# A change to a kernel

A Trainium2 kernel in Tile for eight cores. Each change is traced through the code before it is run; then its result is given, and at the end why.

## The inputs

From the reference program:

~~~python
kernel_name = 'mk_adj_resnorm_d4_adj_r2_1aa055'
~~~

The reference program's inputs, by name, type and shape, before any split over the cores:

~~~text
x: bfloat16 [8, 1024, 128]
adj: bfloat16 [8, 1024, 1024]
nodemask: bfloat16 [8, 1024]
L0_gnn_Wq: bfloat16 [128, 128]
L0_gnn_Wk: bfloat16 [128, 128]
L0_gnn_Wv: bfloat16 [128, 128]
L0_gnn_Wo: bfloat16 [128, 128]
L0_gnn_bo: bfloat16 [128]
L1_gnn_W_w: bfloat16 [128, 128]
L1_gnn_W_b: bfloat16 [128]
L1_gnn_a_w: bfloat16 [256]
L1_gnn_a_b: bfloat16 [1]
L2_gnn_W: bfloat16 [128, 128]
L2_gnn_bW: bfloat16 [128]
L2_gnn_wai: bfloat16 [1, 128]
L2_gnn_bai: bfloat16 [1]
L2_gnn_waj: bfloat16 [1, 128]
L2_gnn_baj: bfloat16 [1]
L3_gnn_W: bfloat16 [128, 128]
L3_gnn_b: bfloat16 [128]
~~~

## The kernel

This version passes the check below. Lines that stand in the diff are not repeated here, as marked.

~~~python
# ... lines 1 to 6 stand in the diff
ACT = mybir.ActivationFunctionType
OP = mybir.AluOpType
PSUM = bass.MemoryType.PSUM
EPS = 1e-5
def input_shard_spec():
    ax = ("core_a", "core_b", "hbm")
    return {
        "x": (ax, None, None),
        "adj": (ax, None, None),
        "nodemask": (ax, None),
    }
def kernel(tc, ins, outs):
    nc = tc.nc
    out = outs[0]
    NB = 8
    pe, dve, act, pool = nc.tensor, nc.vector, nc.scalar, nc.gpsimd
    QBS = [(0, 1), (1, 2), (3, 2), (5, 2), (7, 1)]
    with contextlib.ExitStack() as es:
        cst = es.enter_context(tc.tile_pool(name="cst", bufs=1))
# ... lines 26 to 33 stand in the diff
        ms.enter_context(tc.manual_schedule())
        x_nat = big.tile([128, NB, 128], BF, name="x_nat")
        nc.sync.dma_start(x_nat[:], ins["x"][0, :, :].rearrange("(p b) f -> p b f", b=NB))
        wn = [big.tile([128, 128], BF, name=f"wn{i}") for i in range(7)]
        wnames = ["L0_gnn_Wq", "L0_gnn_Wk", "L0_gnn_Wv", "L0_gnn_Wo", "L1_gnn_W_w", "L2_gnn_W", "L3_gnn_W"]
        act.dma_start(wn[1][:], ins[wnames[1]][:, :])
        act.dma_start(wn[0][:], ins[wnames[0]][:, :])
# ... lines 41 to 46 stand in the diff
            t = big.tile([128, nb, 1024], BF, name=f"an{b0}")
            nc.sync.dma_start(t[:], av[:, b0:b0 + nb, :])
            for i in range(nb):
                an[b0 + i] = t[:, i, :]
        nc.sync.dma_start(wn[2][:], ins[wnames[2]][:, :])
        for b0, nb in [(1, 2), (3, 2), (5, 3)]:
            t = big.tile([128, nb, 1024], BF, name=f"an{b0}")
            nc.sync.dma_start(t[:], av[:, b0:b0 + nb, :])
            for i in range(nb):
                an[b0 + i] = t[:, i, :]
        for i in range(3, 7):
            nc.sync.dma_start(wn[i][:], ins[wnames[i]][:, :])
        cols = cst.tile([128, 8], BF, name="cols")
        nc.sync.dma_start(cols[:, 0:1], ins["L1_gnn_a_w"][128:256].unsqueeze(1))
        nc.sync.dma_start(cols[:, 1:2], ins["L2_gnn_wai"][0, :].unsqueeze(1))
        nc.sync.dma_start(cols[:, 2:3], ins["L2_gnn_waj"][0, :].unsqueeze(1))
        nc.sync.dma_start(cols[:, 3:4], ins["L2_gnn_bW"][:].unsqueeze(1))
        nc.sync.dma_start(cols[:, 4:5], ins["L2_gnn_bai"][:].partition_broadcast(128))
        nc.sync.dma_start(cols[:, 5:6], ins["L2_gnn_baj"][:].partition_broadcast(128))
# ... lines 66 to 71 stand in the diff
        dve.memset(ones1[:], 1.0)
        epst = cst.tile([128, 2], F32, name="epst")
        dve.memset(epst[:, 0:1], EPS)
        dve.memset(epst[:, 1:2], 1.0 + 1e-8)
        hmb = cst.tile([128, 8, 128], BF, name="hmb")
        hm = cst.tile([128, 8], F32, name="hm")
        dve.memset(hm[:], 1.0)
        pool.affine_select(out=hm[:], in_=hm[:], pattern=[[-16, 8]], compare_op=OP.is_ge, fill=0.0, base=0, channel_multiplier=1)
        pool.affine_select(out=hm[:], in_=hm[:], pattern=[[16, 8]], compare_op=OP.is_ge, fill=0.0, base=15, channel_multiplier=-1)
        dve.tensor_copy(hmb[:], hm[:].unsqueeze(2).to_broadcast([128, 8, 128]))
        xT = [big.tile([128, 512], BF, name=f"xT{i}") for i in range(2)]
        wT = [big.tile([128, 132], BF, name=f"wT{i}") for i in range(7)]
        wqk = big.tile([128, 2, 128], BF, name="wqk")
        kT = [big.tile([128, 512], BF, name=f"kT{i}") for i in range(2)]
        qm = [big.tile([128, 8, 128 * nb], BF, name=f"qm{i}") for i, (b0, nb) in enumerate(QBS)]
        vp = [big.tile([128, 4, 8, 17], BF, name=f"vp{i}") for i in range(2)]
# ... lines 88 to 99 stand in the diff
            return xT[b // 4][:, (b % 4) * 128:(b % 4 + 1) * 128]
        def kTb(b):
            return kT[b // 4][:, (b % 4) * 128:(b % 4 + 1) * 128]
        psS = tc.alloc_tile_pool(name="psS", bufs=3, space=PSUM)
        pw = psM.tile([128, 2, 128], BF, name="pw", tag="m")
        tr(pw[:, 0, :], wn[1][:])
        tr(pw[:, 1, :], wn[0][:])
        px0 = psA.tile([128, 4, 128], BF, name="px0", tag="acc")
# ... lines 108 to 125 stand in the diff
            for c in range(8):
                tr(pt[:, c, :], an[b][:, c:1024:8])
            yield
            dst = AT[:, :, b * 128:(b + 1) * 128]
            dve.tensor_copy(dst, pt[:])
            dve.tensor_scalar(WT[:, :, b * 128:(b + 1) * 128], dst, 1e-6, None, op0=OP.add)
            pool.tensor_scalar(MT[:, :, b * 128:(b + 1) * 128], dst, 0.0, None, op0=OP.is_gt)
            yield
        def q_block(qi):
            b0, nb = QBS[qi]
            pq = psM.tile([128, 256], F32, name="pq", tag="m")
            for i in range(nb):
                pe.matmul(pq[:, i * 128:(i + 1) * 128], lhsT=wqk[:, 1, :], rhs=xTb(b0 + i), start=True, stop=True)
            yield
            qs = wk.tile([128, 256], BF, name="qs", tag="qs")
            dve.tensor_copy(qs[:, 0:128 * nb], pq[:, 0:128 * nb])
            for h in range(8):
                dve.tensor_scalar(qm[qi][:, h, :], qs[:, 0:128 * nb], hm[:, h:h + 1], None, op0=OP.mult)
            yield
        def k_half1():
            pk = psM.tile([128, 512], F32, name="pk", tag="m")
            pe.matmul(pk[:], lhsT=wqk[:, 0, :], rhs=xT[1][:], start=True, stop=True)
            dve.tensor_copy(kT[1][:], pk[:])
            yield
        def v_half(hf):
            if hf == 0:
                pw = psM.tile([128, 128], BF, name="pw", tag="m")
                tr(pw[:], wn[2][:])
                dve.tensor_copy(wT[2][:, 0:128], pw[:])
                yield
            pool.memset(vp[hf][:, :, :, 16:17], 1.0)
            pv = psM.tile([128, 4, 128], F32, name="pv", tag="m")
            for b in range(4):
                pe.matmul(pv[:, b, :], lhsT=xT[hf][:, b * 128:(b + 1) * 128], rhs=wT[2][:, 0:128], start=True, stop=True)
            dve.tensor_copy(vp[hf][:, :, :, 0:16], pv[:].rearrange("p b (h d) -> p b h d", d=16))
            yield
        wai_bc = cst.tile([128, 128], BF, name="wai_bc")
        bw_bc = cst.tile([128, 128], BF, name="bw_bc")
# ... lines 164 to 223 stand in the diff
        def post0(qi, acc):
            b0, nb = QBS[qi]
            bs = slice(b0, b0 + nb)
            r = sm.tile([128, 2, 8], F32, name="r", tag="r")
            dve.reciprocal(r[:, 0:nb, :], acc[:, 0:nb, :, 16])
            at = wk.tile([128, 2, 8, 16], BF, name="at", tag="at")
            dve.tensor_tensor(
                out=at[:, 0:nb].rearrange("p a h d -> p (a h) d"), in0=acc[:, 0:nb, :, 0:16].rearrange("p a h d -> p (a h) d"),
                in1=r[:, 0:nb].rearrange("p a h -> p (a h)").unsqueeze(2).to_broadcast([128, nb * 8, 16]), op=OP.mult)
            yield
            pt2 = psM.tile([128, 2, 128], BF, name="pt2", tag="m")
            for i in range(nb):
                tr(pt2[:, i, :], at[:, i, :, :].rearrange("p h d -> p (h d)"))
            atT = wk.tile([128, 2, 128], BF, name="atT", tag="atT")
            dve.tensor_copy(atT[:, 0:nb], pt2[:, 0:nb])
# ... lines 239 to 246 stand in the diff
                tr(pt3[:, i, :], y1[:, b0 + i, :])
            yT = wk.tile([128, 2, 128], BF, name="yT", tag="yT")
            dve.tensor_copy(yT[:, 0:nb], pt3[:, 0:nb])
            mv = sm.tile([128, 2, 2], F32, name="mv", tag="mv")
            for i in range(nb):
                dve.bn_stats(out=st1[:, b0 + i, :], in_=y1[:, b0 + i, :])
            for i in range(nb):
                dve.bn_aggr(out=mv[:, i, :], in_=st1[:, b0 + i, :])
# ... lines 255 to 261 stand in the diff
                dve.tensor_copy(hs[:, bs, :], ph[:, 0:nb])
                src = hs[:, bs, :]
            else:
                src = ph
            yield
            for i in range(nb):
                act.activation(ef[:, b0 + i:b0 + i + 1], src[:, i, 128:129], ACT.Exp, scale=rs1[:, b0 + i:b0 + i + 1])
            yield
            for i in range(nb):
                b = b0 + i
                dve.tensor_scalar(g1[:, b, 0:128], src[:, i, 0:128], rs1[:, b:b + 1], ef[:, b:b + 1], op0=OP.mult, op1=OP.mult)
            pool.tensor_copy(g1[:, bs, 128], ef[:, bs])
# ... lines 274 to 280 stand in the diff
                yield from g
        units = []
        for qi, (b0, nb) in enumerate(QBS):
            for kt in range(8):
                for g in range(nb):
                    units.append((qi, b0, nb, kt, g))
        NU = len(units)
        sc, pt_, accs = {}, {}, {}
        def emit_qk(u):
            qi, b0, nb, kt, g = units[u]
            nh = 8 // nb
            s = psS.tile([128, nh, 128 * nb], F32, name="s", tag="s")
            for w in range(2):
                hh = nh // 2
                pe.matmul(s[:, hh * w:hh * (w + 1), :], lhsT=kTb(kt), rhs=qm[qi][:, g * nh + hh * w:g * nh + hh * (w + 1), :], start=True, stop=True)
            sc[u] = s
        def emit_exp(u):
            qi, b0, nb, kt, g = units[u]
            nh = 8 // nb
# ... lines 300 to 311 stand in the diff
        def emit_av(u):
            qi, b0, nb, kt, g = units[u]
            nh = 8 // nb
            if kt == 0 and g == 0:
                accs[qi] = psA.tile([128, 2, 8, 17], F32, name="acc", tag="acc")
            acc = accs[qi]
            p = pt_.pop(u)
            for hh in range(nh):
                for i in range(nb):
                    pe.matmul(
# ... lines 322 to 339 stand in the diff
                    next(bg[0])
# ... lines 341 to 350 stand in the diff
                emit_exp(u)
            if u + 2 < NU:
                emit_qk(u + 2)
# ... lines 354 to 363 stand in the diff
                qi, b0, nb, kt, g = units[ua]
# ... lines 365 to 454 stand in the diff
        ss3 = cst.tile([128, NB], F32, name="ss3")
        rs3 = cst.tile([128, NB], F32, name="rs3")
# ... lines 457 to 523 stand in the diff
~~~

## The check

Each version is built for the chip and then run in the instruction-level simulator with its race detector on. The run must end, and the outputs must be finite and agree with the reference within bounds. A version can fail by a data race, a semaphore race, a deadlock, NaN or inf, wrong values, a read of memory that it has not written, or a refusal by the build. The simulator fills memory that was never written with NaN and refuses most reads of bytes that still belong to an earlier tile. Tile gives a tile its slot at its first write; tiles of one tag take their slots in the order in which the code first writes them, while other ready work may be reordered; a deadlock over slots is found when the kernel is built.

## Change 1, to the kernel above

~~~diff
--- before.py
+++ after.py
@@ -1,6 +1,7 @@
 import contextlib
 import concourse.bass as bass
 from concourse import mybir
+from concourse.libnrt import PhysicalAddress, get_dma_mask_from_physical, logical_to_physical_core_id
 from concourse.masks import make_identity
 BF = mybir.dt.bfloat16
 F32 = mybir.dt.float32
@@ -26,8 +27,8 @@
         big = es.enter_context(tc.tile_pool(name="big", bufs=1))
         wk = es.enter_context(tc.tile_pool(name="wk", bufs=2))
         sm = es.enter_context(tc.tile_pool(name="sm", bufs=4))
-        ep = es.enter_context(tc.tile_pool(name="ep", bufs=6))
-        pp = es.enter_context(tc.tile_pool(name="pp", bufs=6))
+        ep = es.enter_context(tc.tile_pool(name="ep", bufs=8))
+        pp = es.enter_context(tc.tile_pool(name="pp", bufs=8))
         psM = es.enter_context(tc.tile_pool(name="psM", bufs=1, space=PSUM))
         psA = es.enter_context(tc.tile_pool(name="psA", bufs=1, space=PSUM))
         ms = contextlib.ExitStack()
@@ -41,6 +42,8 @@
         act.preload_act_table_set("natural_log_exp_and_others")
         ident = cst.tile([128, 128], BF, name="ident")
         make_identity(nc, ident[:])
+        cen = cst.tile([128, 128], BF, name="cen")
+        pool.tensor_scalar(cen[:], ident[:], 1.0 / 128.0, None, op0=OP.subtract)
         av = ins["adj"][0, :, :].rearrange("(p b) j -> p b j", b=NB)
         an = [None] * NB
         for b0, nb in [(0, 1)]:
@@ -66,6 +69,7 @@
         rows = cst.tile([1, 4, 128], BF, name="rows")
         for i, n in enumerate(["L0_gnn_bo", "L1_gnn_W_b", "L2_gnn_bW", "L3_gnn_b"]):
             nc.sync.dma_start(rows[:, i, :], ins[n][:].unsqueeze(0))
+        pid = nc.sync.partition_id()
         nmask = cst.tile([128, NB], BF, name="nmask")
         nc.sync.dma_start(nmask[:], ins["nodemask"][0, :].rearrange("(p b) -> p b", b=NB))
         ones1 = cst.tile([1, 128], BF, name="ones1")
@@ -88,12 +92,13 @@
         AT = big.tile([128, NB, 1024], BF, name="AT")
         WT = big.tile([128, NB, 1024], BF, name="WT")
         MT = big.tile([128, NB, 1024], BF, name="MT")
-        xb = big.tile([128, NB, 128], F32, name="xb")
         hs = big.tile([128, NB, 129], F32, name="hs")
         y1 = big.tile([128, NB, 128], BF, name="y1")
         x1b = big.tile([128, NB, 128], F32, name="x1b")
         g1 = big.tile([128, NB, 130], BF, name="g1")
-        bias_bc = cst.tile([128, 4, 128], F32, name="bias_bc")
+        bias_bc = cst.tile([128, 2, 128], F32, name="bias_bc")
+        wTa = big.tile([128, 4, 132], BF, name="wTa")
+        rowc = cst.tile([1, 3, 132], BF, name="rowc")
         def tr(ps_ap, in_ap):
             pe.transpose(ps_ap, in_ap, ident[:])
         def xTb(b):
@@ -108,18 +113,22 @@
         for b in range(4):
             tr(px0[:, b, :], x_nat[:, b, :])
         dve.tensor_copy(wqk[:], pw[:])
-        act.copy(xT[0][:], px0[:].rearrange("p b f -> p (b f)"))
+        dve.tensor_copy(xT[0][:, 0:128], px0[:, 0, :])
+        act.copy(xT[0][:, 128:512], px0[:, 1:4, :].rearrange("p b f -> p (b f)"))
+        pq = psM.tile([128, 128], F32, name="pq", tag="m")
+        pe.matmul(pq[:], lhsT=wqk[:, 1, :], rhs=xTb(0), start=True, stop=True)
+        pk = psS.tile([128, 512], F32, name="pk", tag="s")
+        pe.matmul(pk[:, 0:128], lhsT=wqk[:, 0, :], rhs=xTb(0), start=True, stop=True)
+        qs0 = wk.tile([128, 256], BF, name="qs0", tag="qs")
+        dve.tensor_copy(qs0[:, 0:128], pq[:])
+        act.copy(kT[0][:, 0:128], pk[:, 0:128])
+        for h in range(2):
+            dve.tensor_tensor(out=qm[0][:, 4 * h:4 * h + 4, :], in0=hmb[:, 4 * h:4 * h + 4, :], in1=qs0[:, 0:128].unsqueeze(1).to_broadcast([128, 4, 128]), op=OP.mult)
+        pe.matmul(pk[:, 128:512], lhsT=wqk[:, 0, :], rhs=xT[0][:, 128:512], start=True, stop=True)
+        act.copy(kT[0][:, 128:512], pk[:, 128:512])
         px1 = psS.tile([128, 4, 128], BF, name="px1", tag="s")
         for b in range(4):
             tr(px1[:, b, :], x_nat[:, 4 + b, :])
-        pq = psM.tile([128, 128], F32, name="pq", tag="m")
-        pe.matmul(pq[:], lhsT=wqk[:, 1, :], rhs=xTb(0), start=True, stop=True)
-        pk = psA.tile([128, 512], F32, name="pk", tag="acc")
-        pe.matmul(pk[:], lhsT=wqk[:, 0, :], rhs=xT[0][:], start=True, stop=True)
-        qs0 = wk.tile([128, 256], BF, name="qs0", tag="qs")
-        dve.tensor_copy(qs0[:, 0:128], pq[:])
-        act.copy(kT[0][:], pk[:])
-        dve.tensor_tensor(out=qm[0][:], in0=hmb[:], in1=qs0[:, 0:128].unsqueeze(1).to_broadcast([128, 8, 128]), op=OP.mult)
         dve.tensor_copy(xT[1][:], px1[:].rearrange("p b f -> p (b f)"))
         def at_block(b):
             pt = psM.tile([128, 8, 128], BF, name="pt", tag="m")
@@ -164,60 +173,46 @@
         wsum = cst.tile([128, 1], BF, name="wsum")
         va = cst.tile([128, 128], BF, name="va")
         cab = cst.tile([128, 2], F32, name="cab")
-        wms = cst.tile([128, 4], F32, name="wms")
-        def center_rows(dst, src, mcol):
-            dve.tensor_reduce(out=mcol, in_=src, axis=mybir.AxisListType.X, op=OP.add)
-            dve.tensor_scalar(mcol, mcol, 1.0 / 128.0, None, op0=OP.mult)
-            dve.tensor_scalar(dst, src, mcol, None, op0=OP.subtract)
-        def weights():
-            pb = psM.tile([128, 4, 128], F32, name="pb", tag="m")
-            pe.matmul(pb[:], lhsT=ones1[:], rhs=rows[:], start=True, stop=True)
-            yield
-            bsum = cst.tile([128, 4], F32, name="bsum")
-            for i in range(2):
-                center_rows(bias_bc[:, i, :], pb[:, i, :], bsum[:, i:i + 1])
-            dve.tensor_copy(bias_bc[:, 3, :], pb[:, 3, :])
-            dve.tensor_copy(zrow[:, 0:128], pb[0:1, 2, :])
-            yield
-            xs = cst.tile([128, NB], F32, name="xs")
-            dve.tensor_reduce(out=xs[:], in_=x_nat[:], axis=mybir.AxisListType.X, op=OP.add)
-            dve.tensor_scalar(xs[:], xs[:], 1.0 / 128.0, None, op0=OP.mult)
-            for b in range(NB):
-                pool.tensor_tensor(out=xb[:, b, :], in0=x_nat[:, b, :], in1=bias_bc[:, 0, :], op=OP.add)
-            for b in range(NB):
-                pool.tensor_scalar(xb[:, b, :], xb[:, b, :], xs[:, b:b + 1], None, op0=OP.subtract)
-            yield
-            pw2 = psM.tile([128, 4, 128], BF, name="pw2", tag="m")
+        def weights_a():
+            rsum = cst.tile([1, 3], F32, name="rsum")
+            dve.tensor_reduce(out=rsum[:], in_=rows[:, 0:3, :], axis=mybir.AxisListType.X, op=OP.add)
+            pool.tensor_scalar(rsum[:], rsum[:], 1.0 / 128.0, None, op0=OP.mult)
+            pool.memset(rowc[:], 0.0)
+            for i in range(3):
+                pool.tensor_scalar(rowc[:, i, 0:128], rows[:, i, :], rsum[:, i:i + 1], None, op0=OP.subtract)
+            yield
+            pw2 = psM.tile([128, 4, 128], F32, name="pw2", tag="m")
             for i in range(4):
-                tr(pw2[:, i, :], wn[3 + i][:])
-            yield
-            for i in range(3):
-                center_rows(wT[3 + i][:, 0:128], pw2[:, i, :], wms[:, i:i + 1])
-            dve.tensor_copy(wT[6][:, 0:128], pw2[:, 3, :])
-            yield
-            dve.tensor_copy(wai_bc[:], cols[:, 1:2].to_broadcast([128, 128]))
-            dve.tensor_copy(bw_bc[:], cols[:, 3:4].to_broadcast([128, 128]))
-            dve.tensor_tensor(out=wsum[:], in0=cols[:, 1:2], in1=cols[:, 2:3], op=OP.add)
+                pe.matmul(pw2[:, i, :], lhsT=wn[3 + i][:], rhs=(cen if i < 3 else ident)[:], start=True, stop=True)
+            yield
+            dve.tensor_copy(wTa[:, :, 0:128], pw2[:])
+            yield
+        def weights_b():
+            pb = psM.tile([128, 2, 128], F32, name="pb", tag="m")
+            pe.matmul(pb[:, 0, :], lhsT=ones1[:], rhs=rowc[:, 1, 0:128], start=True, stop=True)
+            pe.matmul(pb[:, 1, :], lhsT=ones1[:], rhs=rows[:, 3, :], start=True, stop=True)
+            yield
+            dve.tensor_copy(bias_bc[:], pb[:])
+            yield
+            pool.tensor_copy(wai_bc[:], cols[:, 1:2].to_broadcast([128, 128]))
+            pool.tensor_copy(bw_bc[:], cols[:, 3:4].to_broadcast([128, 128]))
+            pool.tensor_tensor(out=wsum[:], in0=cols[:, 1:2], in1=cols[:, 2:3], op=OP.add)
+            yield
+            yield
             pr = psM.tile([128, 136], F32, name="pr", tag="m")
             pe.matmul(pr[:, 132:133], lhsT=wn[4][:], rhs=cols[:, 0:1], start=True, stop=True)
             pe.matmul(pr[:, 133:134], lhsT=wn[5][:], rhs=cols[:, 2:3], start=True, stop=True)
             pe.matmul(pr[:, 0:128], lhsT=wn[5][:], rhs=wai_bc[:], start=True, stop=True)
             pe.matmul(pr[:, 128:129], lhsT=bw_bc[:], rhs=wsum[:], start=True, stop=True)
             yield
-            dve.tensor_copy(wT[4][:, 128:129], pr[:, 132:133])
-            dve.tensor_copy(wT[5][:, 128:129], pr[:, 133:134])
+            dve.tensor_copy(wTa[:, 1:3, 128], pr[:, 132:134])
             dve.tensor_copy(va[:], pr[:, 0:128])
-            dve.tensor_tensor(out=cab[:, 0:1], in0=cols[:, 4:5], in1=cols[:, 5:6], op=OP.add)
-            dve.tensor_tensor(out=cab[:, 0:1], in0=pr[:, 128:129], in1=cab[:, 0:1], op=OP.add)
-            dve.tensor_scalar(cab[:, 1:2], cab[:, 0:1], -0.8, None, op0=OP.mult)
-            zm = cst.tile([1, 1], F32, name="zm")
-            dve.tensor_reduce(out=zm[:], in_=zrow[:, 0:128], axis=mybir.AxisListType.X, op=OP.add)
-            dve.tensor_scalar(zm[:], zm[:], 1.0 / 128.0, None, op0=OP.mult)
-            dve.tensor_scalar(zrow[:, 0:128], zrow[:, 0:128], zm[:], None, op0=OP.subtract)
-            dve.memset(zrow[:, 128:129], 0.0)
+            dve.tensor_copy(cab[:, 0:1], pr[:, 128:129])
+            pool.tensor_tensor(out=cab[:, 1:2], in0=cols[:, 4:5], in1=cols[:, 5:6], op=OP.add)
+            pool.tensor_tensor(out=cab[:, 1:2], in0=cab[:, 1:2], in1=cab[:, 0:1], op=OP.add)
+            pool.tensor_scalar(cab[:, 1:2], cab[:, 1:2], -0.8, None, op0=OP.mult)
             pool.memset(g1[:, :, 129:130], 1.0)
             yield
-        zrow = cst.tile([1, 132], BF, name="zrow")
         st1 = cst.tile([128, NB, 6], F32, name="st1")
         rs1 = cst.tile([128, NB], F32, name="rs1")
         ef = cst.tile([128, NB], F32, name="ef")
@@ -239,8 +234,10 @@
             yield
             po = psM.tile([128, 2, 128], F32, name="po", tag="m")
             for i in range(nb):
-                pe.matmul(po[:, i, :], lhsT=atT[:, i, :], rhs=wT[3][:, 0:128], start=True, stop=True)
-            dve.tensor_tensor(out=y1[:, bs, :], in0=po[:, 0:nb], in1=xb[:, bs, :], op=OP.add)
+                pe.matmul(po[:, i, :], lhsT=xTb(b0 + i), rhs=cen[:], start=True, stop=False)
+                pe.matmul(po[:, i, :], lhsT=ones1[:], rhs=rowc[:, 0, 0:128], start=False, stop=False)
+                pe.matmul(po[:, i, :], lhsT=atT[:, i, :], rhs=wTa[:, 0, 0:128], start=False, stop=True)
+            dve.tensor_copy(y1[:, bs, :], po[:, 0:nb])
             yield
             pt3 = psM.tile([128, 2, 128], BF, name="pt3", tag="m")
             for i in range(nb):
@@ -255,7 +252,7 @@
             yield
             ph = psM.tile([128, 2, 129], F32, name="ph", tag="m")
             for i in range(nb):
-                pe.matmul(ph[:, i, :], lhsT=yT[:, i, :], rhs=wT[4][:, 0:129], start=True, stop=True)
+                pe.matmul(ph[:, i, :], lhsT=yT[:, i, :], rhs=wTa[:, 1, 0:129], start=True, stop=True)
             act.activation(rs1[:, bs], mv[:, 0:nb, 1], ACT.Ln, bias=epst[:, 0:1])
             act.activation(rs1[:, bs], rs1[:, bs], ACT.Exp, scale=-0.5)
             if qi < len(QBS) - 1:
@@ -274,7 +271,7 @@
             for i in range(nb):
                 b = b0 + i
                 pool.tensor_scalar(x1b[:, b, :], y1[:, b, :], rs1[:, b:b + 1], None, op0=OP.mult)
-                pool.tensor_tensor(out=x1b[:, b, :], in0=x1b[:, b, :], in1=bias_bc[:, 1, :], op=OP.add)
+                pool.tensor_tensor(out=x1b[:, b, :], in0=x1b[:, b, :], in1=bias_bc[:, 0, :], op=OP.add)
             yield
         def chain(*gens):
             for g in gens:
@@ -300,12 +297,12 @@
             e = ep.tile([128, nh, 128 * nb], BF, name="e", tag="e")
             act.activation(e[:], sc.pop(u)[:], ACT.Exp, scale=0.25)
             pt_[u] = e
-        def emit_wt(u):
+        def emit_wt(u, eng):
             qi, b0, nb, kt, g = units[u]
             nh = 8 // nb
             e = pt_[u]
             p = pp.tile([128, nh, 128 * nb], BF, name="p", tag="p")
-            dve.tensor_tensor(
+            eng.tensor_tensor(
                 out=p[:], in0=e[:],
                 in1=WT[:, kt, b0 * 128:(b0 + nb) * 128].unsqueeze(1).to_broadcast([128, nh, 128 * nb]), op=OP.mult)
             pt_[u] = p
@@ -322,18 +319,10 @@
                         acc[:, i, g * nh + hh, :], lhsT=p[:, hh, i * 128:(i + 1) * 128],
                         rhs=vp[kt // 4][:, kt % 4, g * nh + hh, :],
                         start=(kt == 0 and g == 0 and hh == 0 and i == 0), stop=(kt == 7), skip_group_check=True)
-        bg = []
-        bg.append(at_block(0))
-        bg.append(k_half1())
-        bg.append(v_half(0))
-        bg.append(v_half(1))
-        bg.append(q_block(1))
-        bg.append(at_block(1))
-        bg.append(at_block(2))
-        bg.append(weights())
-        more = {8: [lambda: q_block(2), lambda: at_block(3), lambda: at_block(4)],
-                24: [lambda: q_block(3), lambda: at_block(5), lambda: at_block(6)],
-                40: [lambda: q_block(4), lambda: at_block(7)]}
+        bg = [at_block(0), k_half1(), v_half(0), v_half(1), q_block(1), at_block(1), at_block(2)]
+        more = {9: [lambda: q_block(2), weights_a, weights_b, lambda: at_block(3), lambda: at_block(4)],
+                25: [lambda: q_block(3), lambda: at_block(5), lambda: at_block(6)],
+                41: [lambda: q_block(4), lambda: at_block(7)]}
         def step_bg():
             while bg:
                 try:
@@ -341,10 +330,10 @@
                     return
                 except StopIteration:
                     bg.pop(0)
-        WLAG, ALAG = 0, 3
+        ALAG = 4
         emit_qk(0)
+        step_bg()
         emit_qk(1)
-        step_bg()
         step_bg()
         for u in range(NU + ALAG):
             if u < NU:
@@ -354,10 +343,10 @@
             if u in more:
                 bg.extend(f() for f in more[u])
             step_bg()
-            if u < 8:
+            if u < 7 or u in (12, 15, 18, 21):
                 step_bg()
             if 0 <= u - 1 < NU:
-                emit_wt(u - 1)
+                emit_wt(u - 1, pool if (u % 5 == 3 and 8 < u < NU - 4) else dve)
             if 0 <= u - ALAG < NU:
                 ua = u - ALAG
                 emit_av(ua)
@@ -365,90 +354,99 @@
                 if kt == 7 and g == nb - 1 and qi < len(QBS) - 1:
                     pg_ = post0(qi, accs[qi])
                     next(pg_)
-                    bg.insert(1 if bg else 0, pg_)
+                    bg.insert((1 if bg else 0) if qi else len(bg), pg_)
         while bg:
             step_bg()
+        ms.close()
         psS.release()
         psL = es.enter_context(tc.tile_pool(name="psL", bufs=1, space=PSUM))
-        pa = [psL.tile([128, 2, 130], F32, name=f"pa{g}", tag=f"pa{g}") for g in range(4)]
-        def agg(pa, c, w, lhs, rhs):
+        ini = cst.tile([1, 2, 130], BF, name="ini")
+        dve.memset(ini[:], 0.0)
+        dve.memset(ini[:, :, 128:129], 1e-30)
+        def new_acc(name, init):
+            t = [psL.tile([128, 2, 130], F32, name=f"{name}{g}", tag=f"pa{g}") for g in range(4)]
+            for g in range(4):
+                pe.matmul(t[g][:], lhsT=ones1[:], rhs=init, start=True, stop=False, skip_group_check=True)
+            return t
+        def agg(pa, c, w, lhs, rhs, stop):
             for b in range(8):
-                pe.matmul(pa[b // 2][:, b % 2, 0:w], lhsT=lhs[:, c, b * 128:(b + 1) * 128], rhs=rhs,
-                          start=(c == 0 and b % 2 == 0), stop=(c == 7), skip_group_check=True)
-        last = post0(len(QBS) - 1, accs[len(QBS) - 1])
-        for c in range(7):
-            next(last, None)
-            agg(pa, c, 130, AT, g1[:, c, :])
-        for _ in last:
+                pe.matmul(pa[b // 2][:, b % 2, 0:w], lhsT=lhs(c, b), rhs=rhs, start=False, stop=stop, skip_group_check=True)
+        zin = cst.tile([1, 2, 130], BF, name="zin")
+        dve.memset(zin[:], 0.0)
+        def ATb(c, b):
+            return AT[:, c, b * 128:(b + 1) * 128]
+        pa = new_acc("pa", zin[:])
+        for _ in post0(len(QBS) - 1, accs[len(QBS) - 1]):
             pass
-        agg(pa, 7, 130, AT, g1[:, 7, :])
+        for c in range(8):
+            agg(pa, c, 130, ATb, g1[:, c, :], c == 7)
         x2 = big.tile([128, NB, 128], BF, name="x2")
         y2 = big.tile([128, NB, 128], BF, name="y2")
         g2 = big.tile([128, NB, 130], BF, name="g2")
         dis = cst.tile([128, NB], F32, name="dis")
-        G = [big.tile([128, 512], BF, name=f"G{i}") for i in range(2)]
+        G = big.tile([128, 1024], BF, name="G")
         Fp = cst.tile([128, NB], F32, name="Fp")
         H = cst.tile([128, NB], F32, name="H")
         rd1 = cst.tile([128, NB], F32, name="rd1")
         ss2 = cst.tile([128, NB], F32, name="ss2")
         rs2 = cst.tile([128, NB], F32, name="rs2")
         db = big.tile([128, NB, 128], F32, name="db")
-        junk = wk.tile([128, 128], BF, name="junk", tag="junk")
-        def post1a(g):
-            for i in range(2):
-                b = 2 * g + i
-                dve.reciprocal(rd1[:, b:b + 1], pa[g][:, i, 128:129])
-                dve.scalar_tensor_tensor(out=y2[:, b, :], in0=pa[g][:, i, 0:128], scalar=rd1[:, b:b + 1], in1=x1b[:, b, :], op0=OP.mult, op1=OP.add)
-                act.activation(junk[:], y2[:, b, :], ACT.Square, accum_out=ss2[:, b:b + 1])
+        x2T = big.tile([128, NB, 128], BF, name="x2T")
+        def square(src, acc_):
+            junk = wk.tile([128, 128], BF, name="junk", tag="junk", bufs=4)
+            act.activation(junk[:], src, ACT.Square, accum_out=acc_)
+        for g in range(4):
             bs = slice(2 * g, 2 * g + 2)
-            act.activation(dis[:, bs], pa[g][:, :, 129], ACT.Ln, bias=epst[:, 1:2])
+            dve.reciprocal(rd1[:, bs], pa[g][:, :, 128])
+            for b in (2 * g, 2 * g + 1):
+                dve.scalar_tensor_tensor(out=y2[:, b, :], in0=pa[g][:, b % 2, 0:128], scalar=rd1[:, b:b + 1], in1=x1b[:, b, :], op0=OP.mult, op1=OP.add)
+                square(y2[:, b, :], ss2[:, b:b + 1])
             act.activation(rs2[:, bs], ss2[:, bs], ACT.Ln, scale=1.0 / 128.0, bias=epst[:, 0:1])
             act.activation(rs2[:, bs], rs2[:, bs], ACT.Exp, scale=-0.5)
-            act.activation(dis[:, bs], dis[:, bs], ACT.Exp, scale=-0.5)
-        def post1b(g):
-            for i in range(2):
-                b = 2 * g + i
+            for b in (2 * g, 2 * g + 1):
                 dve.tensor_scalar(x2[:, b, :], y2[:, b, :], rs2[:, b:b + 1], None, op0=OP.mult)
             pt = psL.tile([128, 2, 128], BF, name="pt", tag=f"x{g % 2}")
             for i in range(2):
                 tr(pt[:, i, :], x2[:, 2 * g + i, :])
-            x2T = wk.tile([128, 2, 128], BF, name="x2T", tag="x2T")
-            dve.tensor_copy(x2T[:], pt[:])
-            pz = psM.tile([128, 512], F32, name="pz", tag="m")
-            pg = psA.tile([128, 256], F32, name="pg", tag="acc")
-            pe.matmul(pg[:], lhsT=va[:], rhs=x2T[:].rearrange("p a b -> p (a b)"), start=True, stop=True)
-            act.activation(G[g // 2][:, (g % 2) * 256:(g % 2 + 1) * 256], pg[:], ACT.Exp, scale=-0.8, bias=cab[:, 1:2])
+            dve.tensor_copy(x2T[:, bs, :], pt[:])
+            if g % 2:
+                pg = psA.tile([128, 512], F32, name="pg", tag="acc")
+                pe.matmul(pg[:], lhsT=va[:], rhs=x2T[:, 2 * g - 2:2 * g + 2, :], start=True, stop=True)
+                act.activation(G[:, (g // 2) * 512:(g // 2 + 1) * 512], pg[:], ACT.Exp, scale=-0.8, bias=cab[:, 1:2])
+            pz = psM.tile([128, 2, 129], F32, name="pz", tag="m")
             for i in range(2):
-                pe.matmul(pz[:, i * 129:i * 129 + 129], lhsT=x2T[:, i, :], rhs=wT[5][:, 0:129], start=(i == 0), stop=False, skip_group_check=True)
-                pe.matmul(pz[:, i * 129:i * 129 + 129], lhsT=ones1[:], rhs=zrow[:, 0:129], start=False, stop=True, skip_group_check=True)
+                pe.matmul(pz[:, i, :], lhsT=ones1[:], rhs=rowc[:, 2, 0:129], start=True, stop=False)
+                pe.matmul(pz[:, i, :], lhsT=x2T[:, 2 * g + i, :], rhs=wTa[:, 2, 0:129], start=False, stop=True)
+            act.activation(Fp[:, bs], pz[:, :, 128], ACT.Exp, scale=0.2)
+            act.activation(H[:, bs], pz[:, :, 128], ACT.Exp, scale=0.8)
+            act.activation(g2[:, 2 * g, 0:128], pz[:, 0, 0:128], ACT.Copy, scale=Fp[:, 2 * g:2 * g + 1])
+            dve.tensor_scalar(g2[:, 2 * g + 1, 0:128], pz[:, 1, 0:128], Fp[:, 2 * g + 1:2 * g + 2], None, op0=OP.mult)
+            pool.tensor_copy(g2[:, bs, 128], Fp[:, bs])
+        nH = cst.tile([128, NB], F32, name="nH")
+        g2h = big.tile([128, NB, 130], BF, name="g2h")
+        RELU = {1: pool, 2: dve, 4: pool, 5: dve, 7: dve}
+        for c in RELU:
+            pool.tensor_scalar(nH[:, c:c + 1], H[:, c:c + 1], -1.0, None, op0=OP.mult)
+        for c in RELU:
+            pool.tensor_scalar(g2h[:, c, 0:129], g2[:, c, 0:129], H[:, c:c + 1], None, op0=OP.mult)
+        pa2 = new_acc("pb", ini[:])
+        for c in range(8):
+            t2 = ep.tile([128, 1024], BF, name="t2", tag="e")
+            if c in RELU:
+                act.activation(t2[:], G[:], ACT.Relu, bias=nH[:, c:c + 1])
+            else:
+                dve.tensor_scalar(t2[:], G[:], H[:, c:c + 1], None, op0=OP.max)
+            p2 = pp.tile([128, 1024], BF, name="p2", tag="p")
+            RELU.get(c, dve).tensor_tensor(out=p2[:], in0=t2[:], in1=MT[:, c, :], op=OP.mult)
+            if c in RELU:
+                agg(pa2, c, 129, lambda c, b: MT[:, c, b * 128:(b + 1) * 128], g2h[:, c, 0:129], False)
+            agg(pa2, c, 129, lambda c, b: p2[:, b * 128:(b + 1) * 128], g2[:, c, 0:129], c == 7)
+        for g in range(4):
             bs = slice(2 * g, 2 * g + 2)
-            act.activation(Fp[:, bs], pz[:, 128:258:129], ACT.Exp, scale=0.2)
-            act.activation(H[:, bs], pz[:, 128:258:129], ACT.Exp, scale=0.8)
-            for i in range(2):
-                b = 2 * g + i
-                act.activation(g2[:, b, 0:128], pz[:, i * 129:i * 129 + 128], ACT.Copy, scale=Fp[:, b:b + 1])
-            pool.tensor_copy(g2[:, bs, 128], Fp[:, bs])
-        post1a(0)
-        post1a(1)
-        post1b(0)
-        post1a(2)
-        post1b(1)
-        post1a(3)
-        post1b(2)
-        post1b(3)
+            act.activation(dis[:, bs], pa[g][:, :, 129], ACT.Ln, bias=epst[:, 1:2])
+        act.activation(dis[:], dis[:], ACT.Exp, scale=-0.5)
         for b in range(NB):
-            pool.tensor_scalar(db[:, b, :], bias_bc[:, 3, :], dis[:, b:b + 1], None, op0=OP.mult)
-        pa2 = [psL.tile([128, 2, 130], F32, name=f"pb{g}", tag=f"pa{g}") for g in range(4)]
-        for hf in range(2):
-            for c in range(8):
-                t2 = wk.tile([128, 512], BF, name="t2", tag="t2", bufs=4)
-                dve.tensor_scalar(t2[:], G[hf][:], H[:, c:c + 1], None, op0=OP.max)
-                p2 = wk.tile([128, 512], BF, name="p2", tag="p2", bufs=4)
-                dve.tensor_tensor(out=p2[:], in0=t2[:], in1=MT[:, c, hf * 512:(hf + 1) * 512], op=OP.mult)
-                for i in range(4):
-                    b = hf * 4 + i
-                    pe.matmul(pa2[b // 2][:, b % 2, 0:129], lhsT=p2[:, i * 128:(i + 1) * 128], rhs=g2[:, c, 0:129],
-                              start=(c == 0 and b % 2 == 0), stop=(c == 7), skip_group_check=True)
+            pool.tensor_scalar(db[:, b, :], bias_bc[:, 1, :], dis[:, b:b + 1], None, op0=OP.mult)
         x3 = big.tile([128, NB, 128], BF, name="x3")
         y3 = big.tile([128, NB, 128], BF, name="y3")
         g3 = big.tile([128, NB, 128], BF, name="g3")
@@ -457,67 +455,63 @@
         rd3 = cst.tile([128, NB], F32, name="rd3")
         dr3 = cst.tile([128, NB], F32, name="dr3")
         mdis = cst.tile([128, NB], F32, name="mdis")
-        dve.tensor_tensor(out=mdis[:], in0=dis[:], in1=nmask[:], op=OP.mult)
-        def post2(g):
+        y3T = big.tile([128, NB, 128], BF, name="y3T")
+        pool.tensor_tensor(out=mdis[:], in0=dis[:], in1=nmask[:], op=OP.mult)
+        for g in range(4):
             bs = slice(2 * g, 2 * g + 2)
-            dve.tensor_scalar(rd3[:, bs], pa2[g][:, :, 128], 1e-30, None, op0=OP.max)
-            dve.reciprocal(rd3[:, bs], rd3[:, bs])
-            for i in range(2):
-                b = 2 * g + i
-                dve.scalar_tensor_tensor(out=y3[:, b, :], in0=pa2[g][:, i, 0:128], scalar=rd3[:, b:b + 1], in1=x2[:, b, :], op0=OP.mult, op1=OP.add)
-                act.activation(junk[:], y3[:, b, :], ACT.Square, accum_out=ss3[:, b:b + 1])
+            dve.reciprocal(rd3[:, bs], pa2[g][:, :, 128])
+            for b in (2 * g, 2 * g + 1):
+                dve.scalar_tensor_tensor(out=y3[:, b, :], in0=pa2[g][:, b % 2, 0:128], scalar=rd3[:, b:b + 1], in1=x2[:, b, :], op0=OP.mult, op1=OP.add)
+                square(y3[:, b, :], ss3[:, b:b + 1])
             pt = psL.tile([128, 2, 128], BF, name="pt", tag=f"x{g % 2}")
             for i in range(2):
                 tr(pt[:, i, :], y3[:, 2 * g + i, :])
-            y3T = wk.tile([128, 2, 128], BF, name="y3T", tag="x2T")
-            dve.tensor_copy(y3T[:], pt[:])
+            act.copy(y3T[:, bs, :], pt[:])
             act.activation(rs3[:, bs], ss3[:, bs], ACT.Ln, scale=1.0 / 128.0, bias=epst[:, 0:1])
             act.activation(rs3[:, bs], rs3[:, bs], ACT.Exp, scale=-0.5)
             pz = (psM if g % 2 else psA).tile([128, 2, 128], F32, name="pz", tag="m" if g % 2 else "acc")
             for i in range(2):
-                pe.matmul(pz[:, i, :], lhsT=y3T[:, i, :], rhs=wT[6][:, 0:128], start=True, stop=True)
-            pool.tensor_tensor(out=dr3[:, bs], in0=dis[:, bs], in1=rs3[:, bs], op=OP.mult)
-            for i in range(2):
-                b = 2 * g + i
-                dve.scalar_tensor_tensor(out=g3[:, b, :], in0=pz[:, i, :], scalar=dr3[:, b:b + 1], in1=db[:, b, :], op0=OP.mult, op1=OP.add)
+                pe.matmul(pz[:, i, :], lhsT=y3T[:, 2 * g + i, :], rhs=wTa[:, 3, 0:128], start=True, stop=True)
+            dve.tensor_tensor(out=dr3[:, bs], in0=dis[:, bs], in1=rs3[:, bs], op=OP.mult)
+            for b in (2 * g, 2 * g + 1):
+                dve.scalar_tensor_tensor(out=g3[:, b, :], in0=pz[:, b % 2, :], scalar=dr3[:, b:b + 1], in1=db[:, b, :], op0=OP.mult, op1=OP.add)
                 pool.tensor_scalar(x3[:, b, :], y3[:, b, :], rs3[:, b:b + 1], None, op0=OP.mult)
-        for g in range(4):
-            post2(g)
-        pa3 = [psL.tile([128, 2, 130], F32, name=f"pc{g}", tag=f"pa{g}") for g in range(4)]
-        for c in range(7):
-            agg(pa3, c, 128, AT, g3[:, c, :])
-        x4 = big.tile([128, NB, 128], BF, name="x4")
-        y4 = big.tile([128, NB, 128], F32, name="y4")
+        x4 = [big.tile([128, 2, 128], BF, name=f"x4{g}") for g in range(4)]
+        ev = [big.tile([128, 7, 256], BF, name=f"ev{g}") for g in range(4)]
+        ov = out[:, :, :].rearrange("r (p b) f -> p r (b f)", b=NB)
+        y4 = big.tile([128, NB, 128], BF, name="y4")
         st4 = cst.tile([128, NB, 6], F32, name="st4")
         mv4 = cst.tile([128, NB, 2], F32, name="mv4")
         rs4 = cst.tile([128, NB], F32, name="rs4")
-        for b in range(8):
-            pe.matmul(pa3[b // 2][:, b % 2, 0:128], lhsT=AT[:, 7, b * 128:(b + 1) * 128], rhs=g3[:, 7, :], start=False, stop=False, skip_group_check=True)
-            pe.matmul(pa3[b // 2][:, b % 2, 0:128], lhsT=ident[:], rhs=g3[:, b, :], start=False, stop=True, skip_group_check=True)
-        def post3a(g):
-            for i in range(2):
-                b = 2 * g + i
-                rl = wk.tile([128, 128], F32, name="rl", tag="rl", bufs=4)
-                act.activation(rl[:], pa3[g][:, i, 0:128], ACT.Relu, scale=mdis[:, b:b + 1])
-                dve.tensor_tensor(out=y4[:, b, :], in0=rl[:], in1=x3[:, b, :], op=OP.add)
-                dve.bn_stats(out=st4[:, b, :], in_=y4[:, b, :])
-                dve.bn_aggr(out=mv4[:, b, :], in_=st4[:, b, :])
-            bs = slice(2 * g, 2 * g + 2)
-            act.activation(rs4[:, bs], mv4[:, bs, 1], ACT.Ln, bias=epst[:, 0:1])
-            act.activation(rs4[:, bs], rs4[:, bs], ACT.Exp, scale=-0.5)
-        def post3b(g):
-            for i in range(2):
-                b = 2 * g + i
-                dve.tensor_scalar(x4[:, b, :], y4[:, b, :], mv4[:, b, 0:1], rs4[:, b:b + 1], op0=OP.subtract, op1=OP.mult)
-        post3a(0)
-        for g in range(1, 4):
-            post3a(g)
-            post3b(g - 1)
-        post3b(3)
-        ms.close()
-        every = big.tile([128, 8, NB * 128], BF, name="every")
-        with tc.collective(replica_groups=[list(range(8))], shared_outs=[every[:]], sems=1) as cc:
-            (recv,) = cc.sems
-            inc = cc.remote_dma_broadcast_einops(every[:], x4[:].rearrange("p b f -> p (b f)"), remote_sem=recv, repeat="R p f -> S p R f")
-            cc.wait_inc(recv, inc, acquire=[every[:]])
-        nc.sync.dma_start(out[:, :, :].rearrange("r (p b) f -> p r (b f)", b=NB), every[:])
+        with tc.collective(replica_groups=[list(range(8))], shared_outs=[e[:] for e in ev], sems=4) as cc:
+            pa3 = new_acc("pc", zin[:])
+            for c in range(8):
+                agg(pa3, c, 128, ATb, g3[:, c, :], False)
+                pe.matmul(pa3[c // 2][:, c % 2, 0:128], lhsT=ident[:], rhs=g3[:, c, :], start=False, stop=(c == 7), skip_group_check=True)
+            for g in range(4):
+                bs = slice(2 * g, 2 * g + 2)
+                for b in (2 * g, 2 * g + 1):
+                    rl = wk.tile([128, 128], BF, name="rl", tag="rl", bufs=4)
+                    act.activation(rl[:], pa3[g][:, b % 2, 0:128], ACT.Relu, scale=mdis[:, b:b + 1])
+                    dve.tensor_tensor(out=y4[:, b, :], in0=rl[:], in1=x3[:, b, :], op=OP.add)
+                    dve.bn_stats(out=st4[:, b, :], in_=y4[:, b, :])
+                    dve.bn_aggr(out=mv4[:, b, :], in_=st4[:, b, :])
+                act.activation(rs4[:, bs], mv4[:, bs, 1], ACT.Ln, bias=epst[:, 0:1])
+                act.activation(rs4[:, bs], rs4[:, bs], ACT.Exp, scale=-0.5)
+                for b in (2 * g, 2 * g + 1):
+                    dve.tensor_scalar(x4[g][:, b % 2, :], y4[:, b, :], mv4[:, b, 0:1], rs4[:, b:b + 1], op0=OP.subtract, op1=OP.mult)
+                for arm in tc.SwitchCoreId([mybir.EngineType.Pool], n=128):
+                    rank = arm.logical % 8
+                    phys = [logical_to_physical_core_id(arm.logical - rank + q, arm.node_id_4, trn_type="TRN2") for q in range(8)]
+                    masks = [get_dma_mask_from_physical(phys[q], phys[0]) for q in range(8)]
+                    if rank:
+                        pa_ = PhysicalAddress.from_phys(phys[0])
+                        cc.remote_dma(ev[g][:, rank - 1, :], x4[g][:].rearrange("p b f -> p (b f)"), remote_sem=cc.sems[g],
+                                      pid=pa_.pnc, routing_id=pa_.rid, dma_engine_mask=masks[rank])
+                    else:
+                        if g == 0:
+                            cc.wait_entry_barrier(synchronizes=[])
+                        cc.wait_inc(cc.sems[g], sum(bin(m).count("1") for m in masks[1:]), acquire=[ev[g][:]])
+                with tc.If(pid == 0):
+                    nc.sync.dma_start(ov[:, 0, g * 256:(g + 1) * 256], x4[g][:].rearrange("p b f -> p (b f)"))
+                    nc.sync.dma_start(ov[:, 1:8, g * 256:(g + 1) * 256], ev[g][:])
~~~

### Trace

1. Hunks in order.
- Imports: physical-address helpers.
- Pools `ep`, `pp`: bufs 6 to 8.
- `cen` [128,128] BF by Pool; `pid` on SP.
- `xb` and `zrow` go; `bias_bc` shrinks to two rows; `wTa`, `rowc` are new.
- Start-up: `pk` moves from `psA` to `psS`; K and `qm[0]` split into pieces.
- `weights` becomes `weights_a`, `weights_b`.
- `post0`: three matmuls into `po`; `wTa` replaces `wT`.
- `emit_wt` takes an engine; `bg`, `more`, `ALAG` change.
- `ms.close()` moves up. The tail is rewritten: `new_acc`, `G`, the `RELU` split, late `dis`.
- Collective: broadcast `every` becomes sends into `ev` on rank 0, with four semaphores and a write under `tc.If(pid == 0)`.

2. Start-up. `wqk` is copied before either matmul reads it. `xT[0][:, 0:128]` comes from DVE, 128:512 from ACT; together they cover what `pk[:, 0:128]` and `pk[:, 128:512]` need. Can the second `start=True` in `pk`'s bank spoil the first result? It clears written-bits, not data (the Trainium skill, PSUM page), and the first group is finished. The bank conflict with ACT's read is ordered by Tile's bank tracking. `qm[0]` is covered by heads 0:4 and 4:8. Nothing remains unwritten.

3. Centring algebra. `cen` = I − 1/128. The diagonal 127/128 and off-diagonal −1/128 are exact in bf16. `pe.matmul(pw2[:, i, :], lhsT=wn[3 + i][:], rhs=cen)` is Wᵀ·cen, the transpose centred along outputs; i = 3 uses `ident`. `pw2` is 4·128·4 = 2048 bytes, one bank. `rowc` is zeroed, then columns 0:128 are written for three rows, so `rowc[:, 2, 0:129]` reads a zero at 128. `po` receives centred x, centred bias and centred attention, which equals the old `po + xb`. For nb = 2 the group i = 0 ends before i = 1 starts, so the clearing of bits loses nothing. `wTa[:, 1:3, 128]` gets pr columns 132 and 133, as `wT[4]`, `wT[5]` did. `cab[:, 1]` = −0.8·(bai + baj + pr), the same.

4. Are weights written before `post0(0)` reads them? One `step_bg` consumes one yield. The initial list holds 2+1+2+1+2+2+2 = 12 yields. Two calls precede the loop and u = 0..6 call twice: cumulative 4, 6, 8, 10, 12 after u = 0..4. `k_half1` is yield 3, done before u = 2 emits QK 4. V half 0 (yields 4–5) is done before AV 0 at u = 4. `at_block(1)` and `(2)` are done at u = 4, before `emit_wt(8)` at u = 9.
From u = 9: 2 (q2) + 3 (weights_a) + 6 (weights_b) + 2 + 2 = 15. Extra calls at 12, 15, 18 give 5 at u = 12, 13 at u = 18 and 15 at u = 20. weights_b ends at u = 17. `post0(0)` is made at u = 11 (ua = 7) and appended at `len(bg)`, so it runs after both. q2 is needed at u = 22 and is ready. Blocks 3 and 4 are needed at u = 25 and are ready.

5. Later trips. `post0` has six yields left after the first `next`, so block 0 finishes at u = 25. q3 runs at 26–27. `post0(1)` enters at u = 27 and takes 28–33, `at_block(5)` 34–35, `at_block(6)` 36–37; emit_qk(40) comes at u = 38 and emit_wt(40) at u = 41. At u = 41–44 q4 and `at_block(7)` run, and unit 56 needs them at u = 54 and u = 57. With 64 units, ua = 63 falls at u = 67, the last trip. The single acc slot is drained because `next(pg_)` emits the reads at once before the next `acc` is written. Closed.

6. `emit_wt` on Pool reads `e` and `WT` and writes `p`, all SBUF, so the ban on PSUM for GpSimd is not touched. The same holds for `weights_b`'s Pool lines (they read `cab`, `cols`), `g2h`, `nH` and the Pool mult at c = 1, 4. A `p` tile lives from u+1 to u+4; eight slots suffice.

7. PSUM space. `s` is 4 KiB, two banks, three slots, plus `psM` and `psA`: 8 banks. After release, `pa0..3`, `x0`, `x1` plus the two make 8. `new_acc` writes 260 fp32, 1040 bytes, with `start=True`; it covers every column, so later `start=False` matmuls add. Columns 128 of `ini` hold 1e-30, nonzero in bf16; a row without neighbours gives 0·1e30 = 0, finite.

8. Can slots `pa{g}` deadlock? `pa2 = new_acc("pb", ini[:])` precedes in the text the `dis` reads of `pa[g][:, :, 129]`. The first write of `pb` waits for `pa`'s release, which needs those Ln reads. `ms.close()` now stands before the tail, so other ready work may move ahead. What blocks the reads? In the text they follow ACT's Relu for c = 1, 2, 4, 5, 7, which need `G`, `nH` and `t2` slots. Eight `t2` and eight `p2` fit into eight slots each, once the attention tiles are freed, without any `pb` matmul. Hence the Ln reads need nothing from `pb`; the cycle does not exist. With fewer than eight `pp` slots this argument would need more care.

9. RELU split. max(G,H) = relu(G−H)+H; `t2` has bias −H, and `MT`·(g2·H) is added through `g2h` columns 0:129. c = 7 is in RELU, with stop False and then True. `g2[:, :, 128]` is written by Pool before. The sum agrees with the old form.

10. Third aggregation. The `ident` matmul for block c goes to its own columns after the zero initialisation, so order does not matter. Only `pa3[3][:, 1]` gets `stop=True`. The Trainium skill (PSUM) says `last_mm` has no observable effect and a synchronised mid-group read is permitted; `skip_group_check=True` is set. `rl` and `y4` in bf16 add one rounding of the size that `y1` and `x4` already carry.

11. Collective. Sender q writes `ev[g][:, q-1, :]` (256 elements, as x4[g] flattened) with `masks[q]`; rank 0 waits on `cc.sems[g]` for the popcounts of `masks[1:]`, one semaphore per group, so groups cannot fill each other's count. Rank 0 sends nothing and takes `wait_entry_barrier` explicitly at g = 0. Do senders block on rank 0? Only through entry, and rank 0's Pool then waits only for sends; no cycle shows. Whether a send increments by its mask's popcount is builder behaviour not printed.

12. Output. Shapes are `ov[:, 0, ...]` [128,256] and `ov[:, 1:8, ...]` [128,7,256] from `ev[g]`: equal. `pid` is read on SP, which issues the DMAs. `ev` is read only on core 0, after the acquire. Cores 1–7 no longer write `out`; whether the check compares their copies is not in the printed lines. If it did, NaN would turn up there.

13. SBUF: `ep`/`pp` grow by 8 KiB and new tiles are added, while among others `xb` (4 KiB), the `t2` and `p2` slots of `wk` (8 KiB) and 2 KiB from `every` to `ev` are saved; no sum is warranted.

14. Weighing. No certain fault was found. The riskiest access is the late read of `pa` in `act.activation(dis[:, bs], pa[g][:, :, 129], ...)`, closed by the earlier `ms.close()` and eight `pp` slots. The remaining uncertainty is the output on core 0 alone and the increment counts of the sends. The forecast is a pass.

Verdict before the run: it passes the check (chance of passing: 70 in 100).

### Result

The version passed the check.

## Why change 1 passed

A near version read memory that it had not written, or went out of bounds:

~~~text
concourse.bass_interp.WorkerFailure: Worker process crashed during simulation: 1 (exit code 1), 2 (exit code 1), 3 (exit code 1), 4 (exit code 1), 5 (exit code 1), 6 (exit code 1), 7 (exit code 1), 8 (exit code 1)
Worker 1 raised RuntimeError: Attempt to read data for sbuf tensor wTa_206 (id: 48) accessed memory that's partially uninitialized
(The other workers' errors are in this exception's `raised`, and on stderr.)
~~~

From that version to this one:

~~~diff
--- before.py
+++ after.py
@@ -321,5 +321,5 @@
                         start=(kt == 0 and g == 0 and hh == 0 and i == 0), stop=(kt == 7), skip_group_check=True)
         bg = [at_block(0), k_half1(), v_half(0), v_half(1), q_block(1), at_block(1), at_block(2)]
-        more = {9: [weights_a, lambda: q_block(2), lambda: at_block(3), lambda: at_block(4), weights_b],
+        more = {9: [lambda: q_block(2), weights_a, weights_b, lambda: at_block(3), lambda: at_block(4)],
                 25: [lambda: q_block(3), lambda: at_block(5), lambda: at_block(6)],
                 41: [lambda: q_block(4), lambda: at_block(7)]}
@@ -344,5 +344,5 @@
                 bg.extend(f() for f in more[u])
             step_bg()
-            if u < 7:
+            if u < 7 or u in (12, 15, 18, 21):
                 step_bg()
             if 0 <= u - 1 < NU:
@@ -355,5 +355,5 @@
                     pg_ = post0(qi, accs[qi])
                     next(pg_)
-                    bg.insert(1 if bg else 0, pg_)
+                    bg.insert((1 if bg else 0) if qi else len(bg), pg_)
         while bg:
             step_bg()
~~~

The place that could most easily have broken is the order of Python generators around `wTa`. `post0` reads `wTa[:, 1, 0:129]`; columns 0:128 come from `weights_a`, column 128 only from `weights_b`, by `dve.tensor_copy(wTa[:, 1:3, 128], pr[:, 132:134])`. Conflicting accesses to one buffer take effect in the order the code emits them, so a read emitted before the write finds unwritten bytes.

In the passing version, `post0(0)` is created at u = 11 and appended by `bg.insert((1 if bg else 0) if qi else len(bg), pg_)`, behind `weights_a` and `weights_b`. The latter ends at u = 17, and `post0(0)` resumes only at u = 21.

In the near version the queue from u = 9 is `weights_a`, `q_block(2)`, two `at_block`s, then `weights_b`. At u = 11 `post0(0)` goes to index 1, directly behind the exhausted `weights_a`. It runs at u = 12, 13, 14, and at u = 15 emits the `ph` matmul while column 128 is unwritten. The message names `wTa_206` as "partially uninitialized"; by the code that matmul is the only read of `wTa` emitted before the bytes it reads are written. That a read of unwritten bytes fails the run comes from the message and the check's text. By the code, the new list order with index 1 would still put `post0(0)` ahead of `weights_b` (not run); the `len(bg)` insertion decides.

On a chip. No chip run of this version is shown, and a pass in the simulator leaves that open.

The trace in hindsight. The forecast was right. Step 4 decided it: its counts (12 initial yields, 15 from u = 9, `weights_b` ending at u = 17) and the append at `len(bg)` recount correctly. Step 11 is false in "rank 0's Pool then waits only for sends": `cc.wait_inc` without `block_collective` executes nothing and holds no engine; later accesses of `ev[g]` on that core wait. Step 14 ranked the late `pa` read above the `wTa` order, although the near run failed on `wTa`. The pass settles for the check the doubts in steps 11 and 12, the popcount totals and the output written by core 0 alone; both rested on unprinted behaviour.

To carry over. When a weight tile is filled in parts by separate generators on a hand-stepped queue, find the part written last, and check that the consumer's queue position, from its insertion index, comes after that generator.
